# A change to a kernel

A Trainium2 kernel in raw Bass. Each change is traced through the code before it is run; then its result is given, and at the end why.

## The inputs

From the reference program:

~~~python
kernel_name = 'mk_xattn_seq_d2_seqx_r2_f949a3'
~~~

The reference program's inputs, by name, type and shape:

~~~text
x: float32 [8, 100, 640]
ctx_2048: float32 [8, 722, 1024]
fside_S_0: float32 [100]
L0_xattn_Wq: float32 [640, 640]
L0_xattn_Wk: float32 [640, 1024]
L0_xattn_Wv: float32 [640, 1024]
L0_xattn_Wk_ip: float32 [640, 1024]
L0_xattn_Wv_ip: float32 [640, 1024]
L0_xattn_Wo: float32 [640, 640]
L0_xattn_bo: float32 [640]
L1_xattn_Wq: float32 [640, 640]
L1_xattn_Wk: float32 [1024, 640]
L1_xattn_Wv: float32 [1024, 640]
L1_xattn_Wk_ip: float32 [1024, 640]
L1_xattn_Wv_ip: float32 [1024, 640]
L1_xattn_Wout: float32 [640, 640]
L1_xattn_bout: float32 [640]
~~~

## The kernel

This version passes the check below. Parts that the changes do not touch are left out, as marked.

~~~python
from contextlib import ExitStack
import concourse.bass as bass
import numpy as np
from concourse import mybir
ALU = mybir.AluOpType
ACT = mybir.ActivationFunctionType
AX = mybir.AxisListType
F32 = mybir.dt.float32
F32R = mybir.dt.float32r
F16 = mybir.dt.float16
BF16 = mybir.dt.bfloat16
I32 = mybir.dt.int32
RMAX = bass.bass_isa.ReduceOp.max
P = 128
B, S, C, CC = 8, 100, 640, 1024
TOK = 722
H, D = 20, 32
TEXT = 77
IP = TOK - TEXT
LAYERS = 2
HG = P // D
G = H // HG
KT = CC // P
CT = C // P
KEY = 108
NIP = -(-IP // KEY)
NT = 1 + NIP
TP = TEXT + 1
IPP = KEY * NIP
HALF = IPP // 2
LAST = IP - KEY * (NIP - 1)
TOKP = TP + IPP
Q4 = HG * S
VS = 3 * D + 2
# ... lines 35 to 40 stand in the diff
TOP = 2.0 ** 14
EXP_BITS = 0x7F800000
LOWEST = -3.0e38
def xattn_pair_kernel(nc, ctx_d, x_d, w_d, wq_d, wo_d, bias_d, mask_d, const_d, x1_d, out_d):
    with ExitStack() as stack:
        def sb(name, shape, dt):
            return stack.enter_context(nc.sbuf_tensor(name, shape, dt))
        def psum(name, shape, dt=F32):
            return stack.enter_context(nc.psum_tensor(name, shape, dt))
# ... lines 50 to 71 left out
        k_hi = sb("k_hi", [P, 2, IPP], F32R)
        k_lo = sb("k_lo", [P, 2, IPP], F32R)
        kt32 = sb("kt32", [P, G, TP], F32)
        kt_hi = sb("kt_hi", [P, G, TP], F32R)
# ... lines 76 to 78 left out
        q_hi = sb("q_hi", [P, HG, S], F32R)
        q_lo = sb("q_lo", [P, HG, S], F32R)
        shift = sb("shift", [P, HG, S], F32R)
        sel = sb("sel", [P, 2, KEY], F32R)
# ... lines 83 to 89 left out
        mx = sb("mx", [S, P], F32)
        semq = sb("semq", [S, 2, HALF], F32)
        semk = sb("semk", [KEY, NIP, S], F32)
        ti = sb("ti", [P, 2, HALF], F32)
        pT = sb("pT", [TEXT, S], F32)
        acc = sb("acc", [S, 2, HG, D], F32)
        den = sb("den", [S, 2, HG], F32)
        wscale = sb("wscale", [P, 4], F32)
        winv = sb("winv", [P, 4], F32)
        cs = sb("cs", [P, 8], F32)
        cparts = sb("cparts", [P, KT], F32)
        ws = sb("ws", [P, 4], F32)
# ... lines 102 to 108 stand in the diff
        banks = (bankA, bankB)
        const_in, sel_ok = sem("const_in"), sem("sel_ok")
        w_in, w_chain, w_high, w_low = sem("w_in"), sem("w_chain"), sem("w_high"), sem("w_low")
        ctx_parts = sem("ctx_parts")
        ctx_in, ctx_chain, ctx_high, ctx_low = sem("ctx_in"), sem("ctx_chain"), sem("ctx_high"), sem("ctx_low")
        wq_in, wo_in, xh_in = sem("wq_in"), sem("wo_in"), sem("xh_in")
        x1_out, y_out = sem("x1_out"), sem("y_out")
        lin_full, q_evac, out_evac = sem("lin_full"), sem("q_evac"), sem("out_evac")
        row_full, row_free = sem("row_full"), sem("row_free")
        kt_high, kt_low = sem("kt_high"), sem("kt_low")
        k_full, k_high, k_low = sem("k_full"), sem("k_high"), sem("k_low")
        v_full, vT_ok, vt_full = sem("v_full"), sem("vT_ok"), sem("vt_full")
        v_high, v_res, v_mid, v_parts = sem("v_high"), sem("v_res"), sem("v_mid"), sem("v_parts")
        qrow_ok, qbd_ok, q_high, q_low = sem("qrow_ok"), sem("qbd_ok"), sem("q_high"), sem("q_low")
        s_full, sadd, p_high, p_low = sem("s_full"), sem("sadd"), sem("p_high"), sem("p_low")
        pv_full, pv_read, norm, o_sum = sem("pv_full"), sem("pv_read"), sem("norm"), sem("o_sum")
        probs, pads, inv_ok = sem("probs"), sem("pads"), sem("inv_ok")
        PRIMED = (s_full, pv_full, p_high, p_low, row_free, vt_full, v_res, v_parts, q_low, pv_read, qrow_ok)
        def after(eng, s, n):
            eng.wait_ge(s, n + 1 if s in PRIMED else n)
        def row_uses(l, last):
            names = [(n, 0) for n in ("logit", "ti", "pT", "semq", "semk")] if l else []
            for g in range(G):
# ... lines 132 to 138 stand in the diff
        def is_last(i):
            return isinstance(i, int) and i == B - 1
        def row_use(l, i, name, g=0):
            if name == "kt" and isinstance(i, int):
                return sum(USES[:l])
            return i * len(row_uses(l, False)) + (sum(USES[:l]) + 1 + row_uses(l, is_last(i)).index((name, g)))
        def step(l, i, g):
            return i * G + (l * STEPS + g)
        block = stack.enter_context(nc.Block())
        @block.sync
        def _(sp):
            sp.dma_start(const[:], const_d[:, 0:P + 3 * HG]).then_inc(const_in, 16)
            sp.dma_start(sel_raw, const_d[:, P + 3 * HG:]).then_inc(const_in, 16)
            sp.dma_start(bias[:], bias_d).then_inc(const_in, 16)
            sp.dma_start(mask[:], mask_d).then_inc(const_in, 16)
            sp.dma_start(raw[:], ctx_d[0]).then_inc(ctx_in, 16)
            def linear_half(l, half, first):
                sp.dma_start(xh, (x1_d if l == LAYERS else x_d)[half]).then_inc(xh_in, 16)
            for l in range(LAYERS):
                sp.wait_ge(ctx_low, KT * (l * B + 1))
                sp.dma_start(wq, wq_d[l]).then_inc(wq_in, 16)
                for half in range(2):
# ... lines 161 to 164 left out
                    sp.dma_start(xh, x_d[half]).then_inc(xh_in, 16)
                    if l == 1:
# ... lines 167 to 169 left out
                        sp.wait_ge(out_evac, CT * (half + 1))
                        sp.dma_start(x1_d[half], xh).then_inc(x1_out, 16)
# ... lines 172 to 174 left out
                with sp.Fori(0, B - l) as i:
                    sp.wait_ge(ctx_low, i * KT + KT * (l * B + 1))
                    sp.dma_start(raw[:], ctx_d[bass.ds(i + 1, 1)].rearrange("o p n -> (o p) n")).then_inc(ctx_in, 16)
            sp.wait_ge(ctx_low, KT * LAYERS * B)
# ... lines 179 to 181 left out
            for half in range(2):
# ... lines 183 to 185 left out
                sp.wait_ge(out_evac, CT * (half + 3))
                sp.dma_start(out_d[half], xh).then_inc(y_out, 16)
            sp.wait_ge(y_out, 32)
        @block.tensor
        def _(pe):
            lin = [0]
            def linear(weight, src, half, evac_of):
                for c in range(CT):
                    n = lin[0]
                    if c >= 2:
                        pe.wait_ge(evac_of, CT * half + c - 1)
                    for k in range(CT):
                        mm = nc.tensor.matmul(banks[n % 2][:, 0:MT], weight[:, k, c * P:(c + 1) * P], src(k),
                                              start=(k == 0), stop=(k == CT - 1))
                    mm.then_inc(lin_full, 1)
                    lin[0] += 1
            def out_phase(l):
                for half in range(2):
                    pe.wait_ge(wo_in, 16 * (l + 1))
                    pe.wait_ge(q_evac, CT * (2 * (l + 1) + (half if l == 0 else 0)))
                    if half and l == 1:
                        pe.wait_ge(out_evac, CT * 3)
                    linear(wo, lambda k: qo[:, k, half * MT:(half + 1) * MT], 2 * l + half, out_evac)
                    if l == 0:
                        q_half(1, half)
            def q_half(l, half):
                pe.wait_ge(wq_in, 16 * (l + 1))
                if l:
                    pe.wait_ge(out_evac, CT * (half + 1))
                else:
                    pe.wait_ge(xh_in, 16 * (half + 1))
# ... lines 217 to 229 stand in the diff
            def tokens(a, b):
                return [lambda k, t=t: t[:, k, a:b] for t in (c_hi, c_lo)]
# ... lines 232 to 254 stand in the diff
                for n, t in enumerate(range(4) if c == 0 else range(4, NT)):
                    a = TP + (t - 1) * KEY if t else 0
                    mm = nc.tensor.transpose(banks[c][0:KEY, n * P:(n + 1) * P], vT[:, a:a + KEY], ident)
                mm.then_inc(vt_full, 1)
            def max_scores(l, i, g, h):
                t = step(l, i, g)
                if h == 0:
# ... lines 262 to 278 stand in the diff
                if j == 0:
# ... lines 280 to 286 stand in the diff
                lo = k_lo[:, g % 2, (j - 1) * KEY:j * KEY] if j else kt_lo[:, g, :]
# ... lines 288 to 296 stand in the diff
                    after(pe, p_low, t * NT + NT)
                    after(pe, v_parts, 2 * t + 2)
                    after(pe, pv_read, t)
                for h in range(half * 2, half * 2 + 2):
                    for part, tiles in ((0, (0,)), (1, range(1, NT))):
                        for j in tiles:
                            n = TEXT if j == 0 else LAST if j == NT - 1 else KEY
                            for m, p in enumerate((p_hi, p_lo)):
                                mm = nc.tensor.matmul(pv[:, part, h * VS:(h + 1) * VS], p[0:n, j, h * S:h * S + P],
                                                      vst[0:n, g % 2, j, h, :], start=(j == tiles[0] and m == 0),
                                                      stop=(j == tiles[-1] and m == 1))
                if half:
                    mm.then_inc(pv_full, 1)
            def o_turn(l, i, g):
                pe.wait_ge(o_sum, step(l, i, g) + 1)
                after(pe, row_free, row_use(l, i, "oT", g))
# ... lines 313 to 393 stand in the diff
            for l in range(LAYERS):
                pe.wait_ge(w_low, 8 * (l + 1))
                pe.wait_ge(q_evac, 2 * CT * (l + 1))
# ... lines 397 to 406 stand in the diff
                after(pe, row_free, row_use(l, B - 1, "oT", G - 1) + 1)
                out_phase(l)
        @block.scalar
        def _(act):
            def load_weight(l, w):
                if w or l:
                    act.wait_ge(w_low, 2 * (4 * l + w))
                if l and w == 0:
                    after(act, pv_full, l * STEPS)
                act.dma_start(w_raw, w_d[l * 4 + w]).then_inc(w_in, 16)
            def split_weight(l, w):
                act.wait_ge(w_chain, 6 * (4 * l + w) + 6)
                for n in range(2):
                    a, b = n * KT // 2, (n + 1) * KT // 2
                    nc.scalar.activation(w_hi[:, w, a:b, :].rearrange("p k c -> p (k c)"), w_raw[:, a * C:b * C],
                                         ACT.Copy, scale=wscale[:, w:w + 1]).then_inc(w_high, 1)
            def split_context(k):
                nc.scalar.activation(c_hi[:, k, :], ctx_raw[:, k, :], ACT.Copy, scale=cs[:, 4:5]).then_inc(ctx_high, 1)
            def q_half(l, half):
                for c in range(CT):
                    n = (CT * half + c) if l == 0 else 2 * CT + 2 * CT * half + CT + c
                    act.wait_ge(lin_full, n + 1)
                    nc.scalar.activation(qo[:, c, half * MT:(half + 1) * MT], banks[n % 2][:, 0:MT],
                                         ACT.Copy).then_inc(q_evac, 1)
            def k_text(l, i):
                act.wait_ge(row_full, row_use(l, i, "kt") + 1)
                after(act, s_full, i * G * NT + (l * STEPS + G) * NT)
                nc.scalar.activation(kt32[:].rearrange("p g t -> p (g t)"), rows[:, 0, 0:G * TP], ACT.Copy,
                                     scale=inv[:, 0:1]).then_inc(row_free, 1)
                after(act, row_free, row_use(l, i, "kt") + 1)
                nc.scalar.activation(kt_hi[:], kt32[:], ACT.Copy).then_inc(kt_high, 1)
            def k_unit(l, i, g, c):
                u = step(l, i, g)
                act.wait_ge(k_full, 2 * u + (c + 1))
                if g == G and c == 0:
                    act.wait_ge(inv_ok, i + (l * B + 2))
                after(act, s_full, (u if g == G else u - 1) * NT)
                nc.scalar.activation(k_hi[:, g % G % 2, c * HALF:(c + 1) * HALF], banks[c][:, 0:HALF], ACT.Copy,
                                     scale=inv[:, 1:2]).then_inc(k_high, 1)
            def v_unit(l, i, g, c):
                u = step(l, i, g)
                act.wait_ge(v_full, 2 * u + (c + 1))
                after(act, vt_full, 2 * u)
                if c == 0:
                    nc.scalar.activation(vT[:, 0:TP], bankA[:, 0:TP], ACT.Copy, scale=inv[:, 2:3])
                    last = nc.scalar.activation(vT[:, TP:TP + HALF], bankA[:, TP:TP + HALF], ACT.Copy, scale=inv[:, 3:4])
                else:
                    last = nc.scalar.activation(vT[:, TP + HALF:TOKP], bankB[:, 0:HALF], ACT.Copy, scale=inv[:, 3:4])
                last.then_inc(vT_ok, 1)
            def v_turn(l, i, g, c):
                u = step(l, i, g)
                after(act, vt_full, 2 * u + (c + 1))
                after(act, pv_full, u if g == G else u - 1)
                a, b = (0, 4) if c == 0 else (4, NT)
                nc.scalar.activation(vst[0:KEY, g % G % 2, a:b, :, 0:D].rearrange("p t h d -> p (t h) d"),
                                     banks[c][0:KEY, 0:(b - a) * P].rearrange("p (n d) -> p n d", d=D),
                                     ACT.Copy).then_inc(v_high, 1)
            def q_high_part(l, i, g):
# ... lines 465 to 467 left out
                nc.scalar.activation(q_hi[:], qbd[:], ACT.Copy).then_inc(q_high, 1)
            def exps(l, i, g, j):
                t = step(l, i, g)
                if l and j:
                    act.wait_ge(sadd, (t - STEPS) * NIP + j)
                    src = prob[0:KEY, j % 3, :]
                else:
                    after(act, s_full, t * NT + (j + 1))
                    src = st[0:KEY if j else TP, j % 2, 0:Q4]
# ... lines 477 to 481 left out
                nc.scalar.activation(prob[0:n, j % 3, :], src, ACT.Exp, scale=SC).then_inc(p_high, 1)
            def o_turn(l, i, g):
                act.wait_ge(row_full, row_use(l, i, "oT", g) + 1)
                nc.scalar.activation(qo[:, g, bass.ds(i * S, S)], rows[:, 0, 0:S], ACT.Copy).then_inc(row_free, 1)
            def project(l, i, g):
                return (lambda: k_unit(l, i, g, 0), lambda: k_unit(l, i, g, 1), lambda: v_unit(l, i, g, 0),
                        lambda: v_unit(l, i, g, 1), lambda: v_turn(l, i, g, 0), lambda: v_turn(l, i, g, 1))
            def nothing():
                return (lambda: None,) * 6
            def new_units(l, i):
# ... lines 492 to 501 stand in the diff
                    act.wait_ge(probs, i * 5 + 2)
                    nc.scalar.activation(mx[:, 0:TEXT], rows[0:S, 0, 0:TEXT], ACT.Exp, bias=sm[:, 1:2],
# ... lines 504 to 515 stand in the diff
                    exps(l, i, g, 0)
                    if g:
                        o_turn(l, i, g - 1)
                    exps(l, i, g, 1)
                    v1()
                    exps(l, i, g, 2)
                    exps(l, i, g, 3)
                    t0()
                    exps(l, i, g, 4)
# ... lines 525 to 530 stand in the diff
                    new_units(l, i)
            load_weight(0, 0)
            act.wait_ge(ctx_chain, 6)
            for k in range(KT):
                split_context(k)
# ... lines 536 to 560 left out
        def _(pool):
# ... lines 562 to 564 left out
            def ones_and_pads(l):
                for b in range(2):
                    nc.gpsimd.memset(vst[:, b, :, :, 3 * D:VS].rearrange("p t h v -> p (t h) v"), 1.0)
                for p in (p_hi, p_lo):
                    last = nc.gpsimd.memset(p[:, :, Q4:PW], 0.0)
                last.then_inc(pads, 1)
            def q_spread(l, i, g):
                t = step(l, i, g)
                after(pool, q_low, t)
                if g == G:
                    if l and not isinstance(i, int):
                        pool.wait_ge(row_full, row_use(l, i, "logit") + 1)
                    nc.gpsimd.tensor_copy(q_row[:], qo[:, :, bass.ds(i * S + S, S)]).then_inc(qrow_ok, 1)
                    after(pool, qrow_ok, i + (l * B + 2))
                nc.gpsimd.tensor_tensor(qbd[:], q_row[:, g % G, :].unsqueeze(1).to_broadcast([P, HG, S]),
                                        hmask.unsqueeze(2).to_broadcast([P, HG, S]), ALU.mult).then_inc(qbd_ok, 1)
            def v_turn(l, i, g, c):
                u = step(l, i, g)
                after(pool, v_res, 2 * u + (c + 1))
                a, b = (0, 4) if c == 0 else (4, NT)
                n = (b - a) * HG
                rest = v_rest[0:KEY, 0:n * D].rearrange("p (n d) -> p n d", d=D)
                one = ones[0:KEY, 0:1].unsqueeze(2).to_broadcast([KEY, n, D])
                mid, low = (vst[0:KEY, g % G % 2, a:b, :, m * D:(m + 1) * D].rearrange("p t h d -> p (t h) d")
                            for m in (1, 2))
                nc.gpsimd.tensor_tensor(mid, rest, one, ALU.mult).then_inc(v_mid, 1)
                pool.wait_ge(v_mid, 2 * u + (c + 1))
                nc.gpsimd.tensor_tensor(low, rest, mid, ALU.subtract).then_inc(v_parts, 1)
# ... lines 593 to 618 left out
        def _(dve):
# ... lines 620 to 629 left out
            def weight(l, w):
                n = 4 * l + w
                dve.wait_ge(w_in, 16 * (n + 1))
                nc.vector.tensor_reduce(ws[:, 0:1], w_raw, AX.X, ALU.max, apply_absolute_value=True).then_inc(w_chain, 1)
# ... lines 634 to 640 left out
            def context_part(n, k):
                if k == 0:
                    dve.wait_ge(ctx_in, n * 16 + 16)
                nc.vector.tensor_reduce(cparts[:, k:k + 1], ctx_raw[:, k, :], AX.X, ALU.max,
                                        apply_absolute_value=True).then_inc(ctx_parts, 1)
            def context_max(n):
# ... lines 647 to 653 stand in the diff
            def context_scale(n):
                scale_chain(cs, ctx_chain, n * 6, cs[:, 4:5], cs[:, 5:6])
            def split_context(n, k):
                dve.wait_ge(ctx_high, n * KT + (k + 1))
                nc.vector.scalar_tensor_tensor(c_lo[:, k, :], ctx_raw[:, k, :], cs[:, 4:5], c_hi[:, k, :],
                                               ALU.mult, ALU.subtract).then_inc(ctx_low, 1)
            def out_half(l, half):
                dve.wait_ge(xh_in, 16 * (2 * (l + 1) + half + 1))
# ... lines 662 to 666 left out
            def k_text(l, i):
                dve.wait_ge(kt_high, i + (l * B + 2))
                nc.vector.tensor_tensor(kt_lo[:], kt32[:], kt_hi[:].bitcast(F32), ALU.subtract).then_inc(kt_low, 1)
            def k_unit(l, i, g, c):
                u = step(l, i, g)
                dve.wait_ge(k_high, 2 * u + (c + 1))
                a, b = c * HALF, (c + 1) * HALF
                nc.vector.scalar_tensor_tensor(k_lo[:, g % G % 2, a:b], banks[c][:, 0:HALF], inv[:, 1:2],
                                               k_hi[:, g % G % 2, a:b].bitcast(F32), ALU.mult, ALU.subtract).then_inc(k_low, 1)
            def v_turn(l, i, g, c):
                u = step(l, i, g)
                dve.wait_ge(v_high, 2 * u + (c + 1))
                after(dve, v_parts, 2 * u + c)
                a, b = (0, 4) if c == 0 else (4, NT)
                n = b - a
                nc.vector.tensor_tensor(v_rest[0:KEY, 0:n * P].rearrange("p (n d) -> p n d", d=D),
                                        banks[c][0:KEY, 0:n * P].rearrange("p (n d) -> p n d", d=D),
                                        vst[0:KEY, g % G % 2, a:b, :, 0:D].rearrange("p t h d -> p (t h) d"),
                                        ALU.subtract).then_inc(v_res, 1)
            def q_low_part(l, i, g):
                dve.wait_ge(q_high, step(l, i, g) + 1)
# ... lines 688 to 700 stand in the diff
                after(dve, s_full, step(l, i, g) * NT)
                nc.vector.tensor_tensor(shift[:], rows[:, 0, 0:S].unsqueeze(1).to_broadcast([P, HG, S]),
                                        nmask.unsqueeze(2).to_broadcast([P, HG, S]), ALU.mult).then_inc(row_free, 1)
            def add_semantic(l, i, g, j):
                t = step(l, i, g)
                after(dve, s_full, t * NT + (j + 1))
                after(dve, p_low, t * NT + (j - 2 if j >= 3 else 0))
                nc.vector.tensor_tensor(prob[0:KEY, j % 3, :].rearrange("p (h q) -> p h q", h=HG),
                                        st[0:KEY, j % 2, 0:Q4].rearrange("p (h q) -> p h q", h=HG),
                                        semk[:, j - 1, :].unsqueeze(1).to_broadcast([KEY, HG, S]),
                                        ALU.add).then_inc(sadd, 1)
# ... lines 712 to 717 left out
            def normalise(l, i, g):
                t = step(l, i, g)
                after(dve, pv_full, t + 1)
                out = pv[0:S, :, 0:HG * VS].rearrange("s b (h v) -> s b h v", h=HG)
                nc.vector.reciprocal(den[:], out[:, :, :, 3 * D]).then_inc(norm, 1)
                for b in range(2):
                    nc.vector.tensor_reduce(acc[:, b], out[:, b, :, 0:3 * D].rearrange("s h (m d) -> s h d m", m=3),
                                            AX.X, ALU.add).then_inc(pv_read if b else norm, 1)
                dve.wait_ge(norm, t * 4 + 1)
                nc.vector.tensor_scalar(den[:, 1, :], den[:, 1, :], mask[:, l:l + 1], None, ALU.mult).then_inc(norm, 1)
                dve.wait_ge(norm, t * 4 + 3)
                after(dve, pv_read, t + 1)
                nc.vector.tensor_tensor(acc[:], acc[:], den[:].unsqueeze(3).to_broadcast([S, 2, HG, D]),
                                        ALU.mult).then_inc(norm, 1)
                dve.wait_ge(norm, t * 4 + 4)
                nc.vector.tensor_tensor(acc[:, 0], acc[:, 0], acc[:, 1], ALU.add).then_inc(o_sum, 1)
            def project(l, i, g):
                return (lambda: k_unit(l, i, g, 0), lambda: k_unit(l, i, g, 1), lambda: v_turn(l, i, g, 0),
                        lambda: v_turn(l, i, g, 1))
            def new_scale(l, i):
                if l or not isinstance(i, int):
                    dve.wait_ge(vT_ok, 2 * step(l, i, G))
                dve.wait_ge(ctx_chain, i * 6 + 6 * (l * B + 2))
                nc.vector.tensor_scalar(inv[:], winv[:], cs[:, 5:6], None, ALU.mult).then_inc(inv_ok, 1)
            def new_units(l, i):
                k0, k1, t0, t1 = project(l, i, G)
                k0(), k1()
                k_text(l, i)
# ... lines 746 to 752 stand in the diff
                nc.vector.tensor_scalar(sm[:, 1:2], sm[:, 0:1], -SC, None, ALU.mult).then_inc(probs, 1)
                q_low_part(l, i, 0)
                after(dve, row_free, row_use(l, i, "logit") + 1)
                nc.vector.tensor_reduce(sm[:, 2:3], mx[:, 0:TEXT], AX.X, ALU.add).then_inc(probs, 1)
                dve.wait_ge(probs, i * 5 + 3)
# ... lines 758 to 763 stand in the diff
                dve.wait_ge(row_full, row_use(l, i, "pT") + 1)
                nc.vector.tensor_copy(pT[:], rows[0:TEXT, 0, 0:S]).then_inc(row_free, 1)
                dve.wait_ge(row_full, row_use(l, i, "semq") + 1)
                nc.vector.tensor_scalar(semq[:], rows[0:S, :, 0:HALF], SEM, None, ALU.mult).then_inc(row_free, 1)
# ... lines 768 to 773 stand in the diff
                    new_context = not (l and is_last(i))
                    splits = iter(range(KT)) if g == G - 1 and new_context else iter(())
                    def split(count):
# ... lines 777 to 804 stand in the diff
                            t0()
# ... lines 806 to 815 stand in the diff
                    normalise(l, i, G - 1)
                else:
                    new_units(l, i)
            dve.wait_ge(const_in, 64)
            nc.vector.tensor_copy(sel[:].rearrange("p a k -> p (a k)"), sel_raw).then_inc(sel_ok, 1)
            nc.vector.memset(mx[:], 0.0).then_inc(sel_ok, 1)
            for k in range(KT):
# ... lines 823 to 827 left out
            for l in range(LAYERS):
# ... lines 829 to 833 left out
                if l:
                    dve.wait_ge(ctx_low, KT * (B + 1))
# ... lines 836 to 842 left out
def kernel(x, ctx_2048, fside_S_0, L0_xattn_Wq, L0_xattn_Wk, L0_xattn_Wv, L0_xattn_Wk_ip, L0_xattn_Wv_ip,
# ... lines 844 to 855 left out
    weights = [np.asarray(w).T for w in (L0_xattn_Wk, L0_xattn_Wk_ip, L0_xattn_Wv, L0_xattn_Wv_ip)]
# ... lines 857 to 883 left out
~~~

## The check

Each version is built for the chip and then run in the instruction-level simulator with its race detector on. The run must end, and the outputs must be finite and agree with the reference within bounds. A version can fail by a data race, a semaphore race, a deadlock, NaN or inf, wrong values, a read of memory that it has not written, or a refusal by the build. The simulator fills memory that was never written with NaN and refuses most reads of bytes that still belong to an earlier tile.

## Change 1, to the kernel above

~~~diff
--- before.py
+++ after.py
@@ -35,6 +35,7 @@
 PW = Q4 + 32
 MT = B * S // 2
 STEPS = B * G
+EARLY = 2
 SC = float(D) ** -0.5
 SEM = 0.5
 TINY = 1e-30
@@ -102,7 +103,8 @@
         inv = sb("inv", [P, 4], F32)
         sm = sb("sm", [S, 4], F32)
         primer = sb("primer", [1, 16], F32)
-        bankA, bankB = psum("bankA", [P, 512]), psum("bankB", [P, 512])
+        proj = psum("proj", [P, 2, 512])
+        bankA, bankB = proj[:, 0, :], proj[:, 1, :]
         rows = psum("rows", [P, 2, 512])
         st = psum("st", [P, 2, 512])
         pv = psum("pv", [P, 2, 512])
@@ -132,7 +134,7 @@
                 names += [(n, g) for n in ("max0", "max1", "max2", "max3", "shift")]
                 if g:
                     names.append(("oT", g - 1))
-                if g == G - 2 and not (l and last):
+                if g == G - 3 and not (l and last):
                     names.append(("cmax", g))
             return names + ([] if last else [("kt", 0)]) + [("oT", G - 1)]
         USES = [1 + (B - 1) * len(row_uses(l, False)) + len(row_uses(l, True)) for l in range(LAYERS)]
@@ -217,13 +219,13 @@
                     if half:
                         pe.wait_ge(q_evac, CT)
                 linear(wq, lambda k: xh[:, k, :], 2 * l + half, q_evac)
-            def pairs(out, hi_lo_w, hi_lo_x, n_k, each_k=None):
-                for k in range(n_k):
+            def pairs(out, hi_lo_w, hi_lo_x, ks=range(KT), each_k=None):
+                for k in ks:
                     if each_k:
                         each_k(k)
                     for m, (a, b) in enumerate(((0, 0), (0, 1), (1, 0))):
                         mm = nc.tensor.matmul(out, hi_lo_w[a](k), hi_lo_x[b](k), start=(k == 0 and m == 0),
-                                              stop=(k == n_k - 1 and m == 2))
+                                              stop=(k == KT - 1 and m == 2))
                 return mm
             def weights(w, g):
                 return [lambda k, t=t: t[:, w, k, g * P:(g + 1) * P] for t in (w_hi, w_lo)]
@@ -232,23 +234,30 @@
             def k_text(l, i):
                 after(pe, row_free, row_use(l, i, "kt"))
                 for g in range(G):
-                    mm = pairs(rows[:, 0, g * TP:(g + 1) * TP], weights(0, g), tokens(0, TP), KT)
+                    mm = pairs(rows[:, 0, g * TP:(g + 1) * TP], weights(0, g), tokens(0, TP))
                 mm.then_inc(row_full, 1)
-            def k_unit(l, i, g, c):
+            def k_unit(l, i, g, c, ks=range(KT)):
                 u = step(l, i, g)
-                after(pe, v_res, 2 * u)
+                if ks[0] == 0:
+                    after(pe, v_res, 2 * u - (0 if c or isinstance(i, int) and i < 0 else 1))
                 each = (lambda k: pe.wait_ge(ctx_low, i * KT + (KT * (l * B + 1) + k + 1))) if g == G and c == 0 else None
-                pairs(banks[c][:, 0:HALF], weights(1, g % G), tokens(TP + c * HALF, TP + (c + 1) * HALF),
-                      KT, each).then_inc(k_full, 1)
-            def v_unit(l, i, g, c):
+                mm = pairs(banks[c][:, 0:HALF], weights(1, g % G), tokens(TP + c * HALF, TP + (c + 1) * HALF), ks, each)
+                if ks[-1] == KT - 1:
+                    mm.then_inc(k_full, 1)
+            def v_unit(l, i, g, c, part):
                 u = step(l, i, g)
-                pe.wait_ge(k_low, 2 * u + (c + 1))
+                if part == 0:
+                    pe.wait_ge(k_low, 2 * u + (c + 1))
                 if c == 0:
-                    pairs(bankA[:, 0:TP], weights(2, g % G), tokens(0, TP), KT)
-                    mm = pairs(bankA[:, TP:TP + HALF], weights(3, g % G), tokens(TP, TP + HALF), KT)
+                    if part == 0:
+                        pairs(bankA[:, 0:TP], weights(2, g % G), tokens(0, TP))
+                    mm = pairs(bankA[:, TP:TP + HALF], weights(3, g % G), tokens(TP, TP + HALF),
+                               (range(0, 3), range(3, KT))[part])
                 else:
-                    mm = pairs(bankB[:, 0:HALF], weights(3, g % G), tokens(TP + HALF, TOKP), KT)
-                mm.then_inc(v_full, 1)
+                    mm = pairs(bankB[:, 0:HALF], weights(3, g % G), tokens(TP + HALF, TOKP),
+                               (range(0, KT // 2), range(KT // 2, KT))[part])
+                if part:
+                    mm.then_inc(v_full, 1)
             def v_turn(l, i, g, c):
                 u = step(l, i, g)
                 pe.wait_ge(vT_ok, 2 * u + (c + 1))
@@ -262,17 +271,21 @@
                     pe.wait_ge(q_high, t + 1)
                     pe.wait_ge(k_high, 2 * t + 2)
                     pe.wait_ge(kt_high, i + (l * B + 1))
-                after(pe, row_free, row_use(l, i, f"max{h}", g))
-                nc.tensor.matmul(rows[0:S, 0, 0:HALF], q_hi[:, h, :], k_hi[:, g % 2, 0:HALF], start=True, stop=True)
-                nc.tensor.matmul(rows[0:S, 0, HALF:HALF + TP], q_hi[:, h, :], kt_hi[:, g, :], start=True, stop=True)
-                nc.tensor.matmul(rows[0:S, 1, 0:HALF], q_hi[:, h, :], k_hi[:, g % 2, HALF:IPP],
+                two = g == G - 1
+                after(pe, row_free, row_use(l, i, f"max{h}", g) - (1 if two and h else 0))
+                if two and h == 1:
+                    after(pe, v_res, 2 * t + 2)
+                out = proj if two and h % 2 else rows
+                nc.tensor.matmul(out[0:S, 0, 0:HALF], q_hi[:, h, :], k_hi[:, g % 2, 0:HALF], start=True, stop=True)
+                nc.tensor.matmul(out[0:S, 0, HALF:HALF + TP], q_hi[:, h, :], kt_hi[:, g, :], start=True, stop=True)
+                nc.tensor.matmul(out[0:S, 1, 0:HALF], q_hi[:, h, :], k_hi[:, g % 2, HALF:IPP],
                                  start=True, stop=True).then_inc(row_full, 1)
             def max_turn(l, i, g):
                 after(pe, row_free, row_use(l, i, "shift", g))
                 nc.tensor.transpose(rows[:, 0, 0:S], mx[:], ident[0:S, 0:S]).then_inc(row_full, 1)
             def context_turn(l, i):
                 pe.wait_ge(ctx_chain, i * 6 + (6 * (l * B + 1) + 1))
-                after(pe, row_free, row_use(l, i, "cmax", G - 2))
+                after(pe, row_free, row_use(l, i, "cmax", G - 3))
                 nc.tensor.transpose(rows[:, 0, 0:P], cs[:, 0:1].to_broadcast([P, P]), ident).then_inc(row_full, 1)
             def score_tile(l, i, g, j):
                 t = step(l, i, g)
@@ -280,7 +293,10 @@
                     after(pe, q_low, t + 1)
                     pe.wait_ge(k_low, 2 * t + 2)
                     pe.wait_ge(kt_low, i + (l * B + 1))
-                after(pe, p_high, t * NT + max(j - 1, 0))
+                if l and j > 2:
+                    pe.wait_ge(sadd, (t - STEPS) * NIP + (j - 2))
+                else:
+                    after(pe, p_high, t * NT + max(j - 1, 0))
                 n = KEY if j else TP
                 out = st[0:n, j % 2, 0:Q4]
                 hi = k_hi[:, g % 2, (j - 1) * KEY:j * KEY] if j else kt_hi[:, g, :]
@@ -288,9 +304,12 @@
                 nc.tensor.matmul(out, hi, q_hi[:, :, :], start=True, stop=False)
                 nc.tensor.matmul(out, hi, q_lo[:, :, :], start=False, stop=False)
                 nc.tensor.matmul(out, lo, q_hi[:, :, :], start=False, stop=False)
+            def add_shift(l, i, g, j):
+                n = KEY if j else TP
                 if j == 0:
                     after(pe, row_free, row_use(l, i, "shift", g) + 1)
-                nc.tensor.matmul(out, sel[:, min(j, 1), 0:n], shift[:, :, :], start=False, stop=True).then_inc(s_full, 1)
+                nc.tensor.matmul(st[0:n, j % 2, 0:Q4], sel[:, min(j, 1), 0:n], shift[:, :, :],
+                                 start=False, stop=True).then_inc(s_full, 1)
             def weigh(l, i, g, half):
                 t = step(l, i, g)
                 if half == 0:
@@ -313,81 +332,87 @@
                 nc.tensor.transpose(rows[:, 0, 0:S], acc[:, 0].rearrange("s h d -> s (h d)"),
                                     ident[0:S, 0:S]).then_inc(row_full, 1)
             def project(l, i, g):
-                return (lambda: k_unit(l, i, g, 0), lambda: k_unit(l, i, g, 1), lambda: v_unit(l, i, g, 0),
-                        lambda: v_unit(l, i, g, 1), lambda: v_turn(l, i, g, 0), lambda: v_turn(l, i, g, 1))
-            def nothing():
-                return (lambda: None,) * 6
-            def semantic(l, i, k0):
+                return {
+                    "K0": lambda: k_unit(l, i, g, 0), "K1": lambda: k_unit(l, i, g, 1),
+                    "K1a": lambda: k_unit(l, i, g, 1, range(0, KT // 2)),
+                    "K1b": lambda: k_unit(l, i, g, 1, range(KT // 2, KT)),
+                    "V0a": lambda: v_unit(l, i, g, 0, 0), "V0b": lambda: v_unit(l, i, g, 0, 1),
+                    "V1a": lambda: v_unit(l, i, g, 1, 0), "V1b": lambda: v_unit(l, i, g, 1, 1),
+                    "T0": lambda: v_turn(l, i, g, 0), "T1": lambda: v_turn(l, i, g, 1),
+                    "PVa": lambda: weigh(l, i, g - 2, 0), "PVb": lambda: weigh(l, i, g - 2, 1),
+                }
+            def semantic(l, i, unit):
                 after(pe, qrow_ok, i + (l * B + 1))
                 after(pe, row_free, row_use(l, i, "logit"))
                 for g in range(G):
                     mm = nc.tensor.matmul(rows[0:S, 0, 0:TP], q_row[:, g, :], kt32[:, g, :],
                                           start=(g == 0), stop=(g == G - 1))
                 mm.then_inc(row_full, 1)
+                unit["K0"]()
                 after(pe, row_free, row_use(l, i, "ti"))
                 for c in range(2):
-                    mm = pairs(rows[0:TP, c, 0:HALF], tokens(0, TP), tokens(TP + c * HALF, TP + (c + 1) * HALF), KT)
+                    mm = pairs(rows[0:TP, c, 0:HALF], tokens(0, TP), tokens(TP + c * HALF, TP + (c + 1) * HALF))
                 mm.then_inc(row_full, 1)
                 pe.wait_ge(probs, i * 5 + 5)
                 after(pe, row_free, row_use(l, i, "pT"))
                 nc.tensor.transpose(rows[:, 0, 0:S], mx[:], ident[0:S, 0:S]).then_inc(row_full, 1)
+                unit["K1a"]()
                 after(pe, row_free, row_use(l, i, "semq"))
                 for c in range(2):
                     mm = nc.tensor.matmul(rows[0:S, c, 0:HALF], pT[:], ti[0:TEXT, c, :], start=True, stop=True)
                 mm.then_inc(row_full, 1)
-                k0()
+                unit["K1b"]()
                 after(pe, row_free, row_use(l, i, "semk"))
                 tif = ti[0:TEXT].rearrange("p c t -> p (c t)")
                 for j in range(NIP):
                     mm = nc.tensor.matmul(rows[0:KEY, j // 3, j % 3 * S:(j % 3 + 1) * S],
                                           tif[:, j * KEY:(j + 1) * KEY], pT[:], start=True, stop=True)
                 mm.then_inc(row_full, 1)
+            FIRST = {0: ("K0", "K1", "V0a", "V0b", "V1a", "V1b", "T0", "T1"),
+                     1: ("V0a", "V0b", "V1a", "", "V1b", "", "T0", "T1")}
+            MIDDLE = ("K0", "PVa PVb", "K1", "V0a", "V0b", "V1a V1b", "T0", "T1")
+            LAST_STEP = ("", "", "PVa", "PVb", "", "", "", "")
             def row(l, i):
                 for g in range(G):
-                    new_row = g == G - 1 and not is_last(i)
-                    units = project(l, i, g + 1) if g < G - 1 or new_row else nothing()
-                    k0, k1, v0, v1, t0, t1 = nothing() if g == G - 1 else units
+                    unit = project(l, i, g + 1)
+                    places = [names.split() for names in
+                              (FIRST[l] if g == 0 else LAST_STEP if g == G - 1 else MIDDLE)]
+                    def fill(place):
+                        for name in places[place]:
+                            unit[name]()
+                    if g == G - 1 and not is_last(i):
+                        places[6], places[7] = ["K0"], ["K1"]
                     if l and g == 0:
-                        semantic(l, i, k0)
-                    else:
-                        k0()
-                    max_scores(l, i, g, 0)
-                    if g:
-                        weigh(l, i, g - 1, 0)
-                    max_scores(l, i, g, 1)
-                    if g:
-                        weigh(l, i, g - 1, 1)
-                    max_scores(l, i, g, 2)
-                    k1()
-                    max_scores(l, i, g, 3)
-                    v0()
+                        semantic(l, i, unit)
+                    for h in range(HG):
+                        fill(h)
+                        max_scores(l, i, g, h)
+                    fill(4)
                     max_turn(l, i, g)
-                    score_tile(l, i, g, 0)
+                    score_tile(l, i, g, 0), score_tile(l, i, g, 1)
+                    add_shift(l, i, g, 0), add_shift(l, i, g, 1)
                     if g:
                         o_turn(l, i, g - 1)
-                    score_tile(l, i, g, 1)
-                    if g == G - 2 and not (l and is_last(i)):
+                    if g == G - 3 and not (l and is_last(i)):
                         context_turn(l, i)
-                    v1()
-                    score_tile(l, i, g, 2)
-                    score_tile(l, i, g, 3)
-                    t0()
-                    if new_row:
-                        units[0]()
-                    score_tile(l, i, g, 4)
-                    score_tile(l, i, g, 5)
-                    t1()
-                    if new_row:
-                        units[1]()
-                    score_tile(l, i, g, 6)
-                if new_row:
+                    for j in range(2, NT):
+                        if j % 2 == 0:
+                            fill(5 + (j - 2) // 2)
+                        score_tile(l, i, g, j)
+                        add_shift(l, i, g, j)
+                if is_last(i):
+                    weigh(l, i, G - 1, 0), weigh(l, i, G - 1, 1)
+                    o_turn(l, i, G - 1)
+                else:
                     k_text(l, i)
-                weigh(l, i, G - 1, 0), weigh(l, i, G - 1, 1)
-                for unit in (units[2:4] if new_row else ()):
-                    unit()
-                o_turn(l, i, G - 1)
-                for unit in (units[4:] if new_row else ()):
-                    unit()
+                    weigh(l, i, G - 1, 0), weigh(l, i, G - 1, 1)
+                    for name in ("V0a", "V0b", "V1a", "T0", "V1b"):
+                        unit[name]()
+                    o_turn(l, i, G - 1)
+                    unit["T1"]()
+            pe.wait_ge(const_in, 64)
+            for half in range(2):
+                q_half(0, half)
             pe.wait_ge(const_in, 64)
             for half in range(2):
                 q_half(0, half)
@@ -397,10 +422,10 @@
                 pe.wait_ge(sel_ok, 2)
                 pe.wait_ge(pads, l + 1)
                 first = project(l, -1, G)
-                first[0](), first[1]()
+                first["K0"](), first["K1"]()
                 k_text(l, -1)
-                for unit in first[2:]:
-                    unit()
+                for name in ("V0a", "V0b", "V1a", "T0", "V1b", "T1"):
+                    first[name]()
                 with pe.Fori(0, B - 1) as i:
                     row(l, i)
                 row(l, B - 1)
@@ -492,10 +517,10 @@
                 k0, k1, v0, v1, t0, t1 = project(l, i, G)
                 k0(), k1()
                 k_text(l, i)
-                v0(), v1()
+                v0(), t0(), v1()
                 if not isinstance(i, int):
                     o_turn(l, i, G - 1)
-                t0(), t1()
+                t1()
             def row(l, i):
                 if l:
                     act.wait_ge(row_full, row_use(l, i, "logit") + 1)
@@ -504,12 +529,10 @@
                                          scale=SC).then_inc(row_free, 1)
                 for g in range(G):
                     k0, k1, v0, v1, t0, t1 = project(l, i, g + 1) if g < G - 1 else nothing()
-                    new_context = g == G - 1 and not (l and is_last(i))
                     q_high_part(l, i, g)
                     k0()
-                    if new_context:
-                        act.wait_ge(ctx_chain, i * 6 + 6 * (l * B + 2))
-                        for k in range(KT):
+                    if g == G - 1 and not (l and is_last(i)):
+                        for k in range(EARLY, KT):
                             split_context(k)
                     k1()
                     v0()
@@ -525,6 +548,10 @@
                     exps(l, i, g, 5)
                     t1()
                     exps(l, i, g, 6)
+                    if g == G - 2 and not (l and is_last(i)):
+                        act.wait_ge(ctx_chain, i * 6 + 6 * (l * B + 2))
+                        for k in range(EARLY):
+                            split_context(k)
                 if is_last(i):
                     o_turn(l, i, G - 1)
                 else:
@@ -647,7 +674,7 @@
                 dve.wait_ge(ctx_parts, n * KT + KT)
                 nc.vector.tensor_reduce(cs[:, 0:1], cparts[:], AX.X, ALU.max).then_inc(ctx_chain, 1)
             def context_turn(l, i):
-                dve.wait_ge(row_full, row_use(l, i, "cmax", G - 2) + 1)
+                dve.wait_ge(row_full, row_use(l, i, "cmax", G - 3) + 1)
                 nc.vector.tensor_reduce(cs[:, 1:2], rows[:, 0, 0:P], AX.X, ALU.max).then_inc(ctx_chain, 1)
                 dve.wait_ge(ctx_chain, i * 6 + (6 * (l * B + 1) + 2))
                 nc.vector.tensor_copy(cs[:, 6:7], cs[:, 1:2]).then_inc(row_free, 1)
@@ -688,13 +715,14 @@
                 nc.vector.tensor_tensor(q_lo[:], qbd[:], q_hi[:].bitcast(F32), ALU.subtract).then_inc(q_low, 1)
             def maxima(l, i, g, h):
                 dve.wait_ge(row_full, row_use(l, i, f"max{h}", g) + 1)
-                nc.vector.tensor_reduce(mx[:, h:h + 1], rows[0:S, 0, HALF:HALF + TP], AX.X, ALU.max)
+                src = proj if g == G - 1 and h % 2 else rows
+                nc.vector.tensor_reduce(mx[:, h:h + 1], src[0:S, 0, HALF:HALF + TP], AX.X, ALU.max)
                 if l:
-                    last = nc.vector.tensor_tensor_reduce(out=ti[0:S], in0=rows[0:S, :, 0:HALF], in1=semq[:], scale=1.0,
+                    last = nc.vector.tensor_tensor_reduce(out=ti[0:S], in0=src[0:S, :, 0:HALF], in1=semq[:], scale=1.0,
                                                           scalar=LOWEST, op0=ALU.add, op1=ALU.max,
                                                           accum_out=mx[:, HG + h:HG + h + 1])
                 else:
-                    last = nc.vector.tensor_reduce(mx[:, HG + h:HG + h + 1], rows[0:S, :, 0:HALF], AX.XY, ALU.max)
+                    last = nc.vector.tensor_reduce(mx[:, HG + h:HG + h + 1], src[0:S, :, 0:HALF], AX.XY, ALU.max)
                 last.then_inc(row_free, 1)
             def shift_build(l, i, g):
                 dve.wait_ge(row_full, row_use(l, i, "shift", g) + 1)
@@ -746,7 +774,7 @@
                 if not isinstance(i, int):
                     normalise(l, i, G - 1)
                 t0(), t1()
-            def semantic(l, i):
+            def semantic(l, i, k0, k1):
                 dve.wait_ge(row_full, row_use(l, i, "logit") + 1)
                 nc.vector.tensor_reduce(sm[:, 0:1], rows[0:S, 0, 0:TEXT], AX.X, ALU.max).then_inc(probs, 1)
                 dve.wait_ge(probs, i * 5 + 1)
@@ -758,6 +786,7 @@
                 nc.vector.reciprocal(sm[:, 3:4], sm[:, 2:3]).then_inc(probs, 1)
                 dve.wait_ge(probs, i * 5 + 4)
                 nc.vector.tensor_scalar(mx[:, 0:TEXT], mx[:, 0:TEXT], sm[:, 3:4], None, ALU.mult).then_inc(probs, 1)
+                k0()
                 dve.wait_ge(row_full, row_use(l, i, "ti") + 1)
                 nc.vector.tensor_scalar(ti[0:TP], rows[0:TP, :, 0:HALF], cs[0:TP, 5:6], cs[0:TP, 5:6],
                                         ALU.mult, ALU.mult).then_inc(row_free, 1)
@@ -768,6 +797,7 @@
                 dve.wait_ge(row_full, row_use(l, i, "semk") + 1)
                 nc.vector.tensor_scalar(semk[:].rearrange("p (b t) q -> p b (t q)", b=2),
                                         rows[0:KEY, :, 0:NIP // 2 * S], SEM, None, ALU.mult).then_inc(row_free, 1)
+                k1()
             def row(l, i):
                 for g in range(G):
                     k0, k1, t0, t1 = project(l, i, g + 1) if g < G - 1 else (lambda: None,) * 4
@@ -777,28 +807,29 @@
                         for _, k in zip(range(count), splits):
                             split_context(i + (l * B + 1), k)
                     if l and g == 0:
-                        semantic(l, i)
+                        semantic(l, i, k0, k1)
                     else:
                         q_low_part(l, i, g)
-                    k0()
+                        k0()
                     if g == G - 1 and not is_last(i):
                         new_scale(l, i)
                     maxima(l, i, g, 0)
-                    split(1)
                     maxima(l, i, g, 1)
-                    split(1)
+                    if 0 < g < G - 1:
+                        normalise(l, i, g - 1)
                     maxima(l, i, g, 2)
-                    if g:
+                    if not (l and g == 0):
+                        k1()
+                    maxima(l, i, g, 3)
+                    shift_build(l, i, g)
+                    split(2)
+                    if g == G - 1:
                         normalise(l, i, g - 1)
-                    maxima(l, i, g, 3)
-                    k1()
-                    shift_build(l, i, g)
-                    split(1)
                     for j in range(NT):
                         if l and j < NT - 1:
                             add_semantic(l, i, g, j + 1)
                         prob_low(l, i, g, j)
-                        if g == G - 2 and j == 1 and new_context:
+                        if g == G - 3 and j == 1 and new_context:
                             context_turn(l, i)
                             context_scale(i + (l * B + 1))
                         if j == 3:
@@ -806,10 +837,10 @@
                         if j == 5:
                             t1()
                         if j < 2:
-                            split(2 + j)
-                        if g == 2 and new_context:
+                            split(3)
+                        if g == 1 and new_context:
                             context_part(i + (l * B + 1), j)
-                    if g == 2 and new_context:
+                    if g == 1 and new_context:
                         context_part(i + (l * B + 1), NT)
                         context_max(i + (l * B + 1))
                 if is_last(i):
~~~

### Trace

1. The hunks in order.
- `EARLY = 2` is a constant for the context split.
- `bankA` and `bankB` become the two banks of one PSUM tensor `proj`.
- The `cmax` row use moves from `G - 2` to `G - 3`.
- `pairs` takes `ks`. `k_unit` and `v_unit` split into parts, and the `v_res` wait changes.
- `max_scores` writes `proj` or `rows`.
- `score_tile` loses its last matmul to `add_shift` and, for `l and j > 2`, waits on `sadd`.
- The PE `project`, `semantic` and `row` are rebuilt around named places. The end of that hunk adds `pe.wait_ge(const_in, 64)` and `for half in range(2): q_half(0, half)` in front of the same context lines.
- The prologue uses names.
- ACT reorders `new_units` and moves two context splits earlier.
- DVE moves `cmax`, `maxima`, `k0`, `k1`, `normalise`, the splits and `context_part`.

2. PSUM space. `proj` is 2 x 2 KiB per partition, the same as the two old banks. With `rows`, `st` and `pv` that makes 8 banks of 8. Each of `banks[0]` and `banks[1]` is one 2 KiB bank. Space closes.

3. Numbers: G = 20/4 = 5, HALF = 324, TP = 78, CT = 5, KT = 8, NT = 7. A max output in `out[0:S, 0, 0:402]` stays in one bank.

4. Can `K0` overwrite `bankA` too early? `after(pe, v_res, 2 * u - 1)` for c = 0 with u = 1 wants one real `v_res`. That is the DVE subtract of unit 0, c = 0, the last reader of `bankA`. For c = 1 it wants 2u, the reader of `bankB`. For the prologue's i = -1 it uses 2u in both. Since `ks[0] == 0` holds for `K1a` and not for `K1b`, the bank is guarded at its first write.

5. Can two groups in one bank clear each other? In `V0a` the text group over `bankA[:, 0:TP]` stops before the image group starts. `start` is only at k == 0 and `stop` only at KT - 1, so `V0b` adds where the bits were set. Between `V0a` and `V0b` PE writes at most `rows`, never `bankA`. The accumulation holds.

6. Score tiles. Tiles 0 and 1 use different banks of `st`, each with an open group closed by `add_shift`. At j = 3 in layer 1 the bank held tile 1, read by `add_semantic` for j = 1, and `(t - STEPS) * NIP + 1` counts exactly that. Tile 2 reuses tile 0's bank, whose reader is ACT, and j = 2 takes the `p_high` branch with one finished exp. These reuses are ordered.

7. Last-step maxima. h = 1 writes `proj` after `after(pe, v_res, 2 * t + 2)`, meaning the last projection has left both banks. h = 2 waits for one use fewer than its own, so h = 0 in `rows` is read. h = 3 waits for h = 1 in `proj`. The new row's `K0` sits in place 6, behind `max_turn`, which waits for all four `row_free`. `unit["K0"]` therefore cannot reach `proj` while DVE reads it.

8. The PE start-up lines. The hunk now gives, in sequence: wait `const_in` 64, `q_half(0, 0)`, `q_half(0, 1)`, wait 64 again, `q_half(0, 0)`, `q_half(0, 1)`. The context lines remain and the same three are added, so the projection of layer 0 is issued twice. Does anything make the second pass harmless? Inside `linear`, `n = lin[0]` and `lin[0] += 1`, so the first pass makes n = 0..9 and the second n = 10..19, each with `lin_full` incremented.

9. First pass waits. In half 1, c = 4, n = 9, PE waits `evac_of` = `q_evac` at CT*1 + 4 - 1 = 8. Evacuations 0..7 are known done; 8 and 9 are not.

10. Second pass, half 0, c = 0, n = 10. The waits are `wq_in` 16, `xh_in` 16 and `const_in` 64, all already met. The `pe.wait_ge(q_evac, CT)` stands under `if half`, and even 5 is less than 9. `c >= 2` is false. The matmul writes `banks[10 % 2][:, 0:MT]` = `bankA[:, 0:400]`.

11. The reader there is ACT `q_half(0, 1)` with c = 3, n = 8: `act.wait_ge(lin_full, 9)`, then an activation reading `banks[0][:, 0:MT]` and raising `q_evac` to 9. PE never waits for 9 before n = 10. In-order PE execution orders it only against PE's earlier matmuls, not against ACT's read. The same holds for n = 11 on `bankB` against evacuation 9 (n = 9). The Trainium skill's PSUM page says such a meeting of TensorE write and ScalarE read in one bank and quadrant is not arbitrated.

12. Could the later waits of the second pass restore order? At n = 12 PE waits `q_evac` 1, at n = 19 it waits 8. None reaches 9. The first wait of 10 is `pe.wait_ge(q_evac, 2 * CT * (l + 1))` in the layer loop, after the damage. A hang does not arise either: all second-pass waits are at most 8 and ACT supplies 10.

13. Further effects of the second pass. `lin_full` reaches 20 before `out_phase(0)` issues anything. `lin[0]` then starts that phase at n = 20, while ACT's layer 1 formula counts `2 * CT + 2 * CT * half + CT + c`, i.e. from 15, so `lin_full` 16 is met by the duplicates. ACT may then read banks without the projection it expects. The DVE lines of `out_half` that wait on `lin_full` are left out and are not guessed. `xh` is also read again, in half 0 with half 1's data; the SP lines guarding its reload are left out.

14. ACT and DVE orders otherwise. ACT runs `v0(), t0(), v1()`, matching PE's `V0a V0b V1a T0 V1b`: `T0` needs `vT_ok` from v0, and v1 needs `v_full` from `V1b`. PE's `T0` lies before `V1b`, so nothing circles. In layer 1 `semantic`, DVE does `k0()` before `ti`, and PE issues `K0` before `ti`.

15. Weighing. The rebuilt row looks ordered in the places traced. The duplicated start-up pass is met first, within the first layer's projection, and on every schedule no semaphore orders n = 10's write to `bankA` after the evacuation of n = 8. Wrong values and misread `lin_full` counts would follow later. The forecast is a data race in PSUM.

Verdict before the run: it fails with a data race (chance of passing: 4 in 100).

### Result

The version failed with a data race.

~~~text
PsumBankConflict: PSUM bank conflict (core 0): Activation READ(proj) and the earlier PE WRITE(proj) both use PSUM bank 0, partitions 0-31, and nothing orders them: the earlier instruction is PE instruction #55 and engine Activation is only synchronized with PE instructions through #45.
Prior Instruction I-197 :  PE Matmult out=[dt.float32@proj_set:[[1024, 128], [1, 400]]] in=[dt.float32@raw_set+1600:[[5808, 128], [1, 400]], dt.float32@raw_set+4560:[[5808, 128], [1, 128]]] start_tensor_calc=False stop_tensor_calc=True tile_size=(128, 128) tile_position=(0, 0)  update:S[lin_full]++1
Current Instruction I-6749 : ACT Activation wait:S[lin_full]>=9 out=[dt.float32@qo_set+2800:[[4000, 128], [1, 400]]] in=[dt.float32@proj_set:[[1024, 128], [1, 400]], 0, 1, 0] func=ActivationFunctionType.Copy  update:S[q_evac]++1
~~~

## Trying a fix

Steps 8 to 11 found it. PE instruction #55 ends the duplicated group n = 10 (11 groups of 5 matmuls); #45 ends n = 8, which `lin_full` >= 9 covers. `qo_set+2800` is c = 3, half 1. The repair must issue the start-up pass once, so the three added lines go.

~~~diff
--- before.py
+++ after.py
@@ -411,7 +411,4 @@
                     o_turn(l, i, G - 1)
                     unit["T1"]()
-            pe.wait_ge(const_in, 64)
-            for half in range(2):
-                q_half(0, half)
             pe.wait_ge(const_in, 64)
             for half in range(2):
~~~

One start-up pass leaves n = 0 to 9, so nothing writes bank 0 after n = 8 before `q_evac` 10 is awaited, and the `lin_full` numbers match ACT's formula for layer 1 again. No semaphore or space is added. The risk is a second fault in the rebuilt row, which this early race would have hidden; the waits on `v_res`, `sadd` and `row_free`, recounted for the new order, hold at the printed places. Chance of passing: 90 in 100.

The patched version failed with a data race.

~~~text
RaceCondition: Single-core race (core 0)
WRITE(ti) without proper synchronization with prior op WRITE(ti) which is DVE instruction #1545, but this WRITE is only synchronized with DVE instructions through #1540.
Prior Instruction I-10347 : DVE TENSOR_TENSOR_REDUCE_ADD_MAX out=[dt.float32@ti_set:[[648, 100], [1, 648]], dt.float32@mx_set+4:[[128, 100], [1, 1]]] in=[dt.float32@rows_set:[[1024, 100], [512, 2], [1, 324]], dt.float32@semq_set:[[648, 100], [1, 648]], -300000000000000000000000000000000000000, 1] isa_opcode=174 verify=True op_name=TENSOR_TENSOR_REDUCE_ADD_MAX rd1_en=True subdim=0 shape=CustomDveShape.TTSS imm2=0.0 row=1 perf_max=0 stateful=False 
[cut]
~~~

### A second try, on top of the first

The `proj` conflict is gone; another fault that it hid now shows. Prior #1545 writes `ti` and `mx_set+4`, column HG + h with h = 0, so it is `maxima` h = 0 in layer 1; #1540 is the synchronised bound. The current instruction is cut, likely h = 1 in step G - 1. There change 1 lets PE's h = 1 wait one `row_free` fewer, so `row_full` for h = 1 no longer carries DVE's h = 0 completion. The same gap stands between h = 1 and 2, and between 2 and 3. All of them write `ti[0:S]`. DVE must wait for its own previous completion, while PE keeps its lead over two buffers. `row_use` of max h counts exactly the uses through max h - 1.

~~~diff
--- before.py
+++ after.py
@@ -714,4 +714,6 @@
                 dve.wait_ge(row_full, row_use(l, i, f"max{h}", g) + 1)
                 src = proj if g == G - 1 and h % 2 else rows
+                if g == G - 1 and h:
+                    after(dve, row_free, row_use(l, i, f"max{h}", g))
                 nc.vector.tensor_reduce(mx[:, h:h + 1], src[0:S, 0, HALF:HALF + TP], AX.X, ALU.max)
                 if l:
~~~

Each last-step `maxima` with h > 0 now starts after the previous one has written `ti` and raised `row_free`, so the writes are ordered. The count includes no increment of the waiting call or of a later one, so no circle forms, and the increments it leaves out come after the wait. PE's shorter waits stay. What remains open is a further fault later in layer 1, beyond the place where this run stopped; the other moved DVE calls appear guarded. Chance of passing: 84 in 100.

The patched version passed the check.

The run confirms both cures together; it does not test the second hunk alone, and the patched version was not run on a chip. The `ti` writes are now ordered, but the wait adds more order than needed: it also covers layer 0, where `maxima` writes no `ti`, and holds back the `mx` reduction. The message of the first try was cut before its second writer; that this was a last-step `maxima` is read from the code, and the pass agrees with it. The first forecast's "hold at the printed places" was false: `row_free` left the `ti` writes unordered.

## Why change 1 failed

The rule that decides the first fault is that a PE write over a block in PSUM must be ordered, by a wait or a chain of waits, after the block's last evacuation. Before the change the start-up pass was issued once, and PE's next `q_evac` wait, for 10, stood before the context phase.

A chip could be harmed by the first fault too. PE could overwrite a block before it is read. The Trainium skill's PSUM page adds that TensorE writing while ScalarE reads one bank and quadrant raises `PSUM_COLLISION` and mostly gives the reader wrong data.

The second fault's rule comes from the simulator's race detector: program order on DVE does not by itself order two writes of the same bytes. Before the change PE's full `row_free` count carried the first completion to the second write through `row_full`. In the printed lines nothing reads the `ti` values that `maxima` writes, so the message shows a missing order and no wrong value on a chip.

The trace in hindsight. The forecast was right. Steps 8 to 11 decided it and hold. Step 13's remark on `xh` rests in part on left-out SP lines.

Step 7 is incomplete. It closed the last-step maxima on PSUM alone. In layer 1 each `maxima` also writes `ti[0:S]`, and PE now issues two score sets before DVE has freed the first. The first try made the same omission, and its run showed the race. The patched version adds `after(dve, row_free, ...)` for `g == G - 1 and h`.

To carry over. When a rewritten block ends just before kept start-up lines, check whether those lines are now issued twice, and compare the first repeated PSUM write with the highest evacuation count already waited for. When a wait on one engine is loosened, also look for accesses on other engines, scratch writes included, that the old wait kept apart.
